# A change to a kernel

A Trainium2 kernel in raw Bass. Each change is traced through the code before it is run; then its result is given, and at the end why.

## The inputs

From the reference program:

~~~python
kernel_name = 'mk_gnn_ffn_d1_gnn_r8_0d0028'
~~~

The reference program's inputs, by name, type and shape:

~~~text
x: float32 [1250, 512]
src: int32 [20000]
dst: int32 [20000]
L0_gnn_W_l: float32 [512, 512]
L0_gnn_b_l: float32 [512]
L0_gnn_W_r: float32 [512, 512]
L0_gnn_gamma: float32 [512]
L0_gnn_beta: float32 [512]
L0_ffn_gate_w: float32 [4, 512]
L0_ffn_gate_b: float32 [4]
L0_ffn_ln1_w: float32 [4, 512]
L0_ffn_ln1_b: float32 [4, 512]
L0_ffn_in_proj_w: float32 [4, 1536, 512]
L0_ffn_in_proj_b: float32 [4, 1536]
L0_ffn_out_proj_w: float32 [4, 512, 512]
L0_ffn_out_proj_b: float32 [4, 512]
L0_ffn_ln2_w: float32 [4, 512]
L0_ffn_ln2_b: float32 [4, 512]
L0_ffn_mlp_w1: float32 [4, 256, 512]
L0_ffn_mlp_b1: float32 [4, 256]
L0_ffn_mlp_w2: float32 [4, 512, 256]
L0_ffn_mlp_b2: float32 [4, 512]
~~~

## The kernel

This version passes the check below. Parts that the changes do not touch are left out, as marked.

~~~python
from contextlib import ExitStack
import concourse.bass as bass
from concourse import mybir
F32 = mybir.dt.float32
F16 = mybir.dt.float16
I32 = mybir.dt.int32
ALU = mybir.AluOpType
ACT = mybir.ActivationFunctionType
AX = mybir.AxisListType
N = 1250
D = 512
P = 128
TT = 125
NT = N // TT
NB = 5
BW = N // NB
# ... lines 17 to 26 stand in the diff
LW = NB * LB
DS = D + 5
# ... lines 29 to 32 left out
HD = D // H
# ... lines 34 to 49 left out
FAR = -30000.0
# ... lines 51 to 67 left out
    first = nx // 6 if nx > 4 else nx // 4
# ... lines 69 to 78 left out
def program(nc, x, src, dst, gnn_w, gnn_par, gate_w, gate_b, ew, epar_d, erow, out):
    stack = ExitStack()
    with stack:
        def sem(name):
            return stack.enter_context(nc.semaphore(name))
        def sb(name, shape, dt, where=None):
            return (where or stack).enter_context(nc.sbuf_tensor(name, shape, dt))
# ... lines 86 to 89 left out
        ident = sb("ident", [P, P], F32)
        nblocks = sb("nblocks", [1, NE], I32)
        slots = sb("slots", [TT, NT, 2], I32)
        first_n = sb("first_n", [P, NE], F32)
# ... lines 94 to 130 stand in the diff
        half = sb("half", [P, NT], F32, gnn)
        rstd = sb("rstd", [P, NT], F32, gnn)
        bn6 = sb("bn6", [P, KC, NB, 6], F32, gnn)
        bnmv = sb("bnmv", [P, KC, 2], F32, gnn)
# ... lines 135 to 143 stand in the diff
        ident_h = sb("ident_h", [P, P], F16)
        q_hi = sb("q_hi", [P, 2, LW], F16)
        k_hi = sb("k_hi", [P, 2, LW], F16)
# ... lines 147 to 167 left out
        before = sb("before", [TT, 2, NE, NT], F32, route)
# ... lines 169 to 212 left out
        pp, sbk, stb, pvb = banks[0:2], banks[2:4], banks[4:6], banks[6:8]
        s_x = [sem(f"s_xin{t}") for t in range(NT)]
        s_edges = sem("s_edges")
        s_gw = sem("s_gw")
# ... lines 217 to 250 stand in the diff
        s_hT = sem("s_hT")
        s_bn = sem("s_bn")
        s_bnr = sem("s_bnr")
# ... lines 254 to 260 stand in the diff
        s_routed = sem("s_routed")
        s_epar = sem("s_epar")
        s_ep = sem("s_ep")
        s_pair = sem("s_pair")
        s_idle = sem("s_idle")
# ... lines 266 to 271 left out
        s_nr = [sem(f"s_nr{b}") for b in range(NB)]
# ... lines 273 to 322 left out
        s_rpch = sem("s_rpch")
        s_logit = sem("s_logit")
# ... lines 325 to 333 stand in the diff
        def _(sp):
            def load_piece(e, p):
                if isinstance(e, int):
                    if p >= WB:
                        sp.wait_ge(s_elo, p - WB + 1)
                    rows_of_e = ew[e:e + 1, :, :]
                else:
                    rows_of_e = ew[bass.ds(nc.s_assert_within(e, 0, NE - 1), 1), :, :]
# ... lines 342 to 357 stand in the diff
            sp.dma_start(gate[:, :], gate_w.partition_broadcast(TT)).then_inc(s_gate, 16)
            sp.dma_start(gate_bias[:, :], gate_b.partition_broadcast(TT)).then_inc(s_gate, 16)
            for p in range(QKV_P):
                load_piece(0, p)
            sp.wait_ge(s_marks, 1)
            sp.dma_start(marks_dram, marks[:, :, :, :]).then_inc(s_marksout, 16)
            sp.wait_ge(s_x2out, 16 * NT)
            sp.wait_ge(s_marksout, 16)
            sp.wait_ge(s_scat, 16 * (2 * NT + 2 * NE))
            sp.sem_inc(s_routed, 1)
            sp.dma_start(epar[:, :, :], epar_d).then_inc(s_epar, 16)
            sp.wait_ge(s_nblocks, 1)
            sp.wait_ge(s_econst, 9)
# ... lines 371 to 392 left out
            with sp.Fori(0, NE) as e:
                sp.wait_ge(s_fin, e + 1)
# ... lines 395 to 399 left out
        def _(pool):
            def low_weights(e, p):
                cols = slice(p * WP, (p + 1) * WP)
                pool.wait_ge(s_ehi, e * NWP + (p + 1))
                nc.gpsimd.tensor_tensor(w16[:, 1, cols], w_stage[:, p % WB, :], w16[:, 0, cols],
# ... lines 405 to 452 stand in the diff
            nc.gpsimd.memset(minus_half[:, :], -0.5).then_inc(s_rpch, 1)
            nc.gpsimd.memset(tri[:, :], 1.0).then_inc(s_rpch, 1)
            nc.gpsimd.memset(ones_r[:, :], 1.0).then_inc(s_tri, 1)
            nc.gpsimd.iota(list0[:, :, :], pattern=[[LIST, NE], [0, NT]], base=0, channel_multiplier=0,
                           allow_small_or_imprecise_dtypes=True).then_inc(s_tri, 1)
            nc.gpsimd.iota(pad_iota[:, :, :], pattern=[[LIST, NE], [P, 2]], base=0, channel_multiplier=1,
                           allow_small_or_imprecise_dtypes=True).then_inc(s_tri, 1)
            nc.gpsimd.iota(pos[:, :], pattern=[[1, LW]], base=0, channel_multiplier=0,
                           allow_small_or_imprecise_dtypes=True).then_inc(s_tri, 1)
            pool.wait_ge(s_rpch, 2)
            nc.gpsimd.affine_select(out=tri[:, :], in_=tri[:, :], compare_op=ALU.is_gt, fill=0.0,
                                    base=0, pattern=[[1, TT]], channel_multiplier=-1).then_inc(s_tri, 1)
            pool.wait_ge(s_rmv, 1)
            nc.gpsimd.tensor_tensor(rrstd[:, :], rmv[:, :, 1], minus_half[:, :], ALU.pow).then_inc(s_rr, 1)
            nc.gpsimd.memset(zeros[:, :], 0.0).then_inc(s_zero, 1)
            nc.gpsimd.iota(rows[:, :, D + 4], pattern=[[TT, NT]], base=-int(NOT_A_ROW), channel_multiplier=1,
                           allow_small_or_imprecise_dtypes=True).then_inc(s_rr, 1)
# ... lines 470 to 508 left out
            def expert_pool(e, nb):
# ... lines 510 to 571 left out
                pool.sem_inc(s_given, 1)
                for r in (taken, normed, summed, added, gathered):
                    r.settle()
            with nc.gpsimd.Fori(0, NE) as e:
                nb_e = nc.gpsimd.value_load(nblocks[0:1, bass.ds(e, 1)], min_val=1, max_val=NB)
                for nb in range(1, NB + 1):
                    with nc.gpsimd.If(nb_e == nb):
                        expert_pool(e, nb)
        @block.scalar
        def _(act):
# ... lines 582 to 633 stand in the diff
                                     scale=scale[:, c:c + 1]).then_inc(s_relu, 1)
# ... lines 635 to 641 left out
            act.sem_inc(s_taken, 2)
            act.sem_inc(s_exp, 2)
            filled = Tally(act, "act_filled", 0)
            split = Tally(act, "act_split", 2)
            divided = Tally(act, "act_divided", 1)
            act.sem_inc(s_on, 2)
# ... lines 648 to 660 left out
            def expert_act(e, nb):
# ... lines 662 to 740 left out
                for k in range(2 * ns):
                    hc, s = k // ns, k % ns
                    cn = spans[s][1]
                    act.wait_ge(s_pp, filled.at(k + 1))
                    act.wait_ge(s_split, split.at(k - 1))
                    nc.scalar.activation(t32[:, k % 2, 0:cn], pp[k % 2][:, 0:cn], ACT.Gelu,
                                         bias=ep[:, B1 + hc:B1 + hc + 1]).then_inc(s_taken, 1)
# ... lines 748 to 752 left out
            with nc.scalar.Fori(0, NE) as e:
                nb_e = nc.scalar.value_load(nblocks[0:1, bass.ds(e, 1)], min_val=1, max_val=NB)
                for nb in range(1, NB + 1):
                    with nc.scalar.If(nb_e == nb):
                        expert_act(e, nb)
# ... lines 758 to 846 stand in the diff
                if t >= 2:
                    pe.wait_ge(s_x2, t - 1)
# ... lines 849 to 855 left out
            nc.tensor.matmul(banks[0][0:TT, 0:2 * NE * NT], tri[:, :], members, start=True, stop=True).then_inc(s_pref, 1)
            nc.tensor.matmul(banks[1][:, 0:2 * NE * NT], ones_r[:, :], members, start=True, stop=True).then_inc(s_tot, 1)
# ... lines 858 to 865 left out
            split = Tally(pe, "pe_split", 2)
# ... lines 867 to 1043 left out
        def _(dve):
            chain = [0]
            def link(ins):
# ... lines 1047 to 1137 stand in the diff
            link(last)
            nc.vector.tensor_scalar(bnmv[:, :, 1], bnmv[:, :, 1], EPS, None, ALU.add).then_inc(s_bn, 1)
            dve.wait_ge(s_bnr, 1)
            link(nc.vector.tensor_tensor(scale[:, :], bnr[:, :], par[:, 1, :], ALU.mult))
            link(nc.vector.tensor_tensor(shift[:, :], bnmv[:, :, 0], scale[:, :], ALU.mult))
# ... lines 1143 to 1152 stand in the diff
                    last = nc.vector.bn_stats(rst6[:, t, :], src_rows(t)).then_inc(s_rst, 1)
# ... lines 1154 to 1157 left out
                nc.vector.tensor_scalar(rmv[:, :, 1], rmv[:, :, 1], EPS, None, ALU.add).then_inc(s_rmv, 1)
                dve.wait_ge(s_rr, stage * 2 + 1)
            dve.wait_ge(s_x2, NT)
            row_stats(lambda t: x2[:, t, :], 0)
            for t in range(NT):
                nc.vector.tensor_scalar(rows[:, t, 0:D], x2[:, t, :], rmv[:, t, 0:1], rrstd[:, t:t + 1],
                                        ALU.subtract, ALU.mult).then_inc(s_xf, 1)
# ... lines 1165 to 1488 left out
def kernel(**inputs):
# ... lines 1490 to 1495 left out
    def by_chunk(w):
        w = w.transpose(0, 2, 1)
        return w.reshape(NE, -1, P, w.shape[2]).transpose(0, 2, 1, 3).reshape(NE, P, -1)
# ... lines 1499 to 1506 stand in the diff
        'gate_w': a['L0_ffn_gate_w'],
        'gate_b': a['L0_ffn_gate_b'].reshape(1, NE),
# ... lines 1509 to 1525 left out
~~~

## The check

Each version is built for the chip and then run in the instruction-level simulator with its race detector on. The run must end, and the outputs must be finite and agree with the reference within bounds. A version can fail by a data race, a semaphore race, a deadlock, NaN or inf, wrong values, a read of memory that it has not written, or a refusal by the build. The simulator fills memory that was never written with NaN and refuses most reads of bytes that still belong to an earlier tile.

## Change 1, to the kernel above

~~~diff
--- before.py
+++ after.py
@@ -17,10 +17,14 @@
 KC = D // P
 E_EDGES = 20000
 NCH = E_EDGES // TT
-G = 8
+G = 2
 NG = NCH // G
-GS = 5
-GH = G // 2
+NEST = 16
+RING = 4
+NA = N + 2
+ROWS16 = 112
+Y_EARLY = 5
+Y_BESIDE = ((5, 6, 7), (8, 9))
 EPS = 1e-5
 NE = 4
 LB = 256
@@ -94,37 +98,36 @@
         x2_mem = sb("x2_mem", [P, NTL * DS], F32)
         x2 = x2_mem[0:TT, 0:NT * D].rearrange("p (t d) -> p t d", t=NT)
         w_raw = x2_mem[:, 0:2 * KC * D]
+        x2_rows = x2_mem[0:TT, 0:NT * D]
         banks = [stack.enter_context(nc.psum_tensor(f"bank{i}", [P, 512], F32)) for i in range(8)]
         gnn = ExitStack()
         big = sb("big", [P, NT * D], F32, gnn)
         xn = big[0:TT, :].rearrange("p (t d) -> p t d", t=NT)
         h_gnn = big[:, 0:KC * N].rearrange("p (c n) -> p c n", c=KC)
-        xn_hi = sb("xn_hi", [TT, NT, D], F16, gnn)
-        xn_lo = sb("xn_lo", [TT, NT, D], F16, gnn)
         xnT_hi = sb("xnT_hi", [P, KC, N], F16, gnn)
         xnT_lo = sb("xnT_lo", [P, KC, N], F16, gnn)
+        y_hi = sb("y_hi", [TT, NT, D], F16, gnn)
+        y_lo = sb("y_lo", [TT, NT, D], F16, gnn)
         at_hi = sb("at_hi", [TT, NT, N], F16, gnn)
         at_lo = sb("at_lo", [TT, NT, N], F16, gnn)
-        onehot = sb("onehot", [P, 2 * KC * N], F16, gnn)
-        oh_src = onehot[0:TT, :].rearrange("p (v g n) -> p v g n", v=2, g=GH)
-        agg = onehot[:, :].rearrange("p (h c n) -> p h c n", h=2, c=KC)
-        oh_dst = sb("oh_dst", [TT, 2, GH, TT], F16, gnn)
+        oh_src = sb("oh_src", [TT, RING, G, NA], F16, gnn)
+        oh_dst = sb("oh_dst", [TT, RING, G, TT], F16, gnn)
         iota = sb("iota", [TT, N], F16, gnn)
-        edge_i = sb("edge_i", [TT, 2, NCH], I32, gnn)
-        edge = sb("edge", [TT, 2, NCH], F32, gnn)
-        a_row = sb("a_row", [TT, 2, N], F32, gnn)
-        a_turn = sb("a_turn", [TT, 2, 4 * TT], F32, gnn)
+        edge_i = sb("edge_i", [TT, 2, G, NG], I32, gnn)
+        edge = sb("edge", [TT, 2, G, 2 * NG], F32, gnn)
+        a_row = sb("a_row", [TT, NA], F32, gnn)
+        a_turn = sb("a_turn", [TT, 3, 4 * TT], F32, gnn)
         w_hi = sb("w_hi", [P, 2, KC, D], F16, gnn)
         w_lo = sb("w_lo", [P, 2, KC, D], F16, gnn)
         par = sb("par", [P, 3, KC], F32, gnn)
-        span = sb("span", [P, 2, NG], F32, gnn)
-        span_all = sb("span_all", [P, 2, NG], F32, gnn)
-        tile0 = sb("tile0", [1, NT, NG], F32, gnn)
-        meet_f = sb("meet_f", [1, 2, NT, NG], F32, gnn)
+        reach = sb("reach", [NG, 2], F32, gnn)
+        tile_lo = sb("tile_lo", [NG, NT], F32, gnn)
+        g_up = sb("g_up", [NG, 1], F32, gnn)
+        g_down = sb("g_down", [NG, 1], F32, gnn)
+        meet_f = sb("meet_f", [NG, 2, NT], F32, gnn)
+        meet_v = sb("meet_v", [NG, 2, NT], F32, gnn)
+        meet_c = sb("meet_c", [2 * NT, 1], F32, gnn)
         meets = sb("meets", [1, 2, NT], I32, gnn)
-        edge_to = sb("edge_to", [1, 2, NT], F32, gnn)
-        g1 = sb("g1", [1, NG], F32, gnn)
-        ones_h = sb("ones_h", [TT, P], F16, gnn)
         zrow = sb("zrow", [1, 640], F16, gnn)
         st6 = sb("st6", [P, NT, 6], F32, gnn)
         mv = sb("mv", [P, NT, 2], F32, gnn)
@@ -135,9 +138,8 @@
         bnr = sb("bnr", [P, KC], F32, gnn)
         scale = sb("scale", [P, KC], F32, gnn)
         shift = sb("shift", [P, KC], F32, gnn)
-        rc = sb("rc", [P, 2, BW], F32, gnn)
-        agg_f = sb("agg_f", [P, 2, BW], F32, gnn)
-        x_again = sb("x_again", [TT, 2, D], F32, gnn)
+        rc = sb("rc", [TT, 2], F32, gnn)
+        minus_one = sb("minus_one", [TT, 1], F32, gnn)
         gnn.close()
         w_stage = sb("w_stage", [P, WB, WP], F32)
         w16 = sb("w16", [P, 2, WCOLS], F16)
@@ -217,34 +219,38 @@
         s_par = sem("s_par")
         s_id = sem("s_id")
         s_const = sem("s_const")
+        s_ones = sem("s_ones")
         s_mv = sem("s_mv")
         s_rstd = sem("s_rstd")
         s_xn = sem("s_xn")
-        s_xhi = sem("s_xhi")
-        s_xlo = sem("s_xlo")
         s_whi = sem("s_whi")
         s_wlo = sem("s_wlo")
         s_xt = sem("s_xt")
         s_xthi = sem("s_xthi")
         s_xtlo = sem("s_xtlo")
-        s_span = sem("s_span")
-        s_span_all = sem("s_span_all")
+        s_y1 = sem("s_y1")
+        s_yhi = sem("s_yhi")
+        s_ylo = sem("s_ylo")
+        s_edge = sem("s_edge")
+        s_edgeT = sem("s_edgeT")
+        s_reach = sem("s_reach")
+        s_meetv = sem("s_meetv")
+        s_meetT = sem("s_meetT")
+        s_meetc = sem("s_meetc")
+        s_meetR = sem("s_meetR")
         s_meets = sem("s_meets")
         s_dch = sem("s_dch")
-        s_oh = [sem(f"s_oh{v}") for v in range(2)]
-        s_ohused = [sem(f"s_ohused{v}") for v in range(2)]
+        s_oh = sem("s_oh")
+        s_ohused = sem("s_ohused")
         s_arow = sem("s_arow")
         s_acopy = sem("s_acopy")
+        s_rc0 = sem("s_rc0")
+        s_rc1 = sem("s_rc1")
+        s_gw1 = sem("s_gw1")
+        s_ascale = sem("s_ascale")
         s_at = sem("s_at")
         s_athi = sem("s_athi")
         s_atlo = sem("s_atlo")
-        s_cnt = sem("s_cnt")
-        s_rc = sem("s_rc")
-        s_sum = sem("s_sum")
-        s_aggf = sem("s_aggf")
-        s_agghi = sem("s_agghi")
-        s_agglo = sem("s_agglo")
-        s_rc0 = sem("s_rc0")
         s_st = sem("s_st")
         s_bn6 = sem("s_bn6")
         s_h = sem("s_h")
@@ -254,7 +260,7 @@
         s_scale = sem("s_scale")
         s_relu = sem("s_relu")
         s_back = sem("s_back")
-        s_xagain = [sem(f"s_xagain{i}") for i in range(2)]
+        s_xagain = sem("s_xagain")
         s_x2 = sem("s_x2")
         s_x2out = sem("s_x2out")
         s_pch = sem("s_pch")
@@ -325,9 +331,10 @@
         w_r = w_raw.rearrange("p (m c n) -> p m c n", m=2, c=KC)
         x_t = x.rearrange("(t p) d -> p t d", p=TT)
         out_t = out.rearrange("(t p) d -> p t d", p=TT)
-        b_at = [banks[6], banks[7]]
-        ab = [banks[0:3], banks[3:6]]
-        A_COLS = [(0, 512), (512, 512), (1024, N - 1024)]
+        b_t = [banks[6], banks[7]]
+        b_h = [banks[3], banks[4]]
+        ab = banks[0:3]
+        A_COLS = [(0, 512), (512, 512), (1024, N + 1 - 1024)]
         AT_COLS = [(0, 4), (4, 4), (8, 2)]
         block = stack.enter_context(nc.Block())
         @block.sync
@@ -342,16 +349,15 @@
                     sp.wait_ge(s_elo, e * NWP + (p - WB + 1))
                 sp.dma_start(w_stage[:, p % WB, :], rows_of_e[:, :, p * WP:(p + 1) * WP].rearrange(
                     "a p n -> (a p) n")).then_inc(s_wst[p % WB], 16)
-            sp.dma_start(edge_i[:, 0, :], src).then_inc(s_edges, 16)
-            sp.dma_start(edge_i[:, 1, :], dst).then_inc(s_edges, 16)
+            sp.dma_start(edge_i[:, 1, :, :], dst.rearrange("p (i g) -> p i g", i=G)).then_inc(s_edges, 16)
+            sp.dma_start(edge_i[:, 0, :, :], src.rearrange("p (i g) -> p i g", i=G)).then_inc(s_edges, 16)
             for t in range(NT):
-                sp.dma_start(xn[:, t, :], x_t[:, t, :]).then_inc(s_x[t], 16)
-            sp.dma_start(w_raw, gnn_w).then_inc(s_gw, 16)
+                for r in (slice(0, ROWS16), slice(ROWS16, TT)):
+                    sp.dma_start(xn[r, t, :], x_t[r, t, :]).then_inc(s_x[t], 16)
             sp.dma_start(par[:, :, :], gnn_par).then_inc(s_par, 16)
-            for t in range(NT):
-                if t >= 2:
-                    sp.wait_ge(s_x2, t - 1)
-                sp.dma_start(x_again[:, t % 2, :], x_t[:, t, :]).then_inc(s_xagain[t % 2], 16)
+            sp.wait_ge(s_wlo, 2)
+            for r in (slice(0, ROWS16), slice(ROWS16, TT)):
+                sp.dma_start(x2[r, :, :], x_t[r, :, :]).then_inc(s_xagain, 16)
             for t in range(NT):
                 sp.wait_ge(s_x2, t + 1)
                 sp.dma_start(out_t[:, t, :], x2[:, t, :]).then_inc(s_x2out, 16)
@@ -405,48 +411,46 @@
                                         ALU.subtract).then_inc(s_elo, 1)
             nc.gpsimd.memset(ident[:, :], 0.0).then_inc(s_pch, 1)
             nc.gpsimd.memset(half[:, :], -0.5).then_inc(s_pch, 1)
-            nc.gpsimd.memset(ones_h[:, :], 1.0).then_inc(s_const, 1)
-            nc.gpsimd.memset(zrow[:, :], 0.0).then_inc(s_const, 1)
-            nc.gpsimd.iota(iota[:, :], pattern=[[1, N]], base=0, channel_multiplier=0,
+            nc.gpsimd.iota(tile_lo[:, :], pattern=[[TT, NT]], base=0, channel_multiplier=0,
                            allow_small_or_imprecise_dtypes=True).then_inc(s_const, 1)
-            nc.gpsimd.iota(tile0[:, :, :], pattern=[[TT, NT], [0, NG]], base=0, channel_multiplier=0,
+            nc.gpsimd.iota(g_up[:, :], pattern=[[0, 1]], base=1, channel_multiplier=1,
                            allow_small_or_imprecise_dtypes=True).then_inc(s_const, 1)
-            nc.gpsimd.iota(g1[:, :], pattern=[[1, NG]], base=1, channel_multiplier=0,
+            nc.gpsimd.iota(g_down[:, :], pattern=[[0, 1]], base=NG, channel_multiplier=-1,
                            allow_small_or_imprecise_dtypes=True).then_inc(s_const, 1)
             pool.wait_ge(s_pch, 2)
             nc.gpsimd.affine_select(out=ident[:, :], in_=ident[:, :], compare_op=ALU.not_equal, fill=1.0,
                                     base=0, pattern=[[-1, P]], channel_multiplier=1).then_inc(s_id, 1)
-            pool.wait_ge(s_span, 1)
-            for k in range(2):
-                nc.gpsimd.partition_all_reduce(span_all[:, k, :], span[:, k, :], P,
-                                               bass.bass_isa.ReduceOp.max).then_inc(s_span_all, 1)
-            pool.wait_ge(s_mv, 1)
-            nc.gpsimd.tensor_tensor(rstd[0:TT, :], mv[0:TT, :, 1], half[0:TT, :], ALU.pow).then_inc(s_rstd, 1)
-            for t in range(NT):
-                pool.wait_ge(s_xhi, t + 1)
-                nc.gpsimd.tensor_tensor(xn_lo[:, t, :], xn[:, t, :], xn_hi[:, t, :], ALU.subtract).then_inc(s_xlo, 1)
+            nc.gpsimd.iota(iota[:, :], pattern=[[1, N]], base=0, channel_multiplier=0,
+                           allow_small_or_imprecise_dtypes=True).then_inc(s_const, 1)
+            nc.gpsimd.memset(zrow[:, :], 0.0).then_inc(s_const, 1)
+            nc.gpsimd.memset(oh_src[:, :, :, N:NA], 1.0).then_inc(s_ones, 1)
+            nc.gpsimd.memset(minus_one[:, :], -1.0).then_inc(s_rc1, 1)
+            for half_t in range(2):
+                tiles = slice(half_t * NB, (half_t + 1) * NB)
+                pool.wait_ge(s_mv, half_t + 1)
+                nc.gpsimd.tensor_tensor(rstd[0:TT, tiles], mv[0:TT, tiles, 1], half[0:TT, tiles],
+                                        ALU.pow).then_inc(s_rstd, 1)
             for m in range(2):
                 pool.wait_ge(s_whi, m + 1)
                 nc.gpsimd.tensor_tensor(w_lo[:, m, :, :], w_r[:, m, :, :], w_hi[:, m, :, :],
                                         ALU.subtract).then_inc(s_wlo, 1)
             pool.sem_inc(s_atlo, 2)
-            with nc.gpsimd.Fori(0, NT // 2) as tt:
-                for u in range(2):
-                    t = tt * 2 + u
-                    for k, (s0, sn) in enumerate(AT_COLS):
-                        pool.wait_ge(s_athi, t * 3 + (k + 3))
-                        pool.sem_inc(s_idle, 1)
-                        nc.gpsimd.tensor_tensor(at_lo[:, s0:s0 + sn, bass.ds(t * TT, TT)],
-                                                a_turn[:, (3 * u + k) % 2, 0:sn * TT].rearrange(
-                                                    "p (s n) -> p s n", s=sn),
-                                                at_hi[:, s0:s0 + sn, bass.ds(t * TT, TT)],
-                                                ALU.subtract).then_inc(s_atlo, 1)
-            pool.sem_inc(s_agglo, 2)
-            with nc.gpsimd.Fori(0, NB) as b:
-                for c in range(KC):
-                    pool.wait_ge(s_agghi, b * KC + (c + 1))
-                    nc.gpsimd.tensor_tensor(agg[:, 1, c, bass.ds(b * BW, BW)], agg_f[:, c % 2, :],
-                                            agg[:, 0, c, bass.ds(b * BW, BW)], ALU.subtract).then_inc(s_agglo, 1)
+            pool.wait_ge(s_rc1, 1)
+            with nc.gpsimd.Fori(0, NT) as t:
+                pool.wait_ge(s_acopy, t + 1)
+                pool.sem_inc(s_idle, 1)
+                nc.gpsimd.tensor_scalar(rc[:, 0:1], a_row[:, N:N + 1], 1.0, None, ALU.max).then_inc(s_rc0, 1)
+                pool.wait_ge(s_rc0, t + 1)
+                nc.gpsimd.tensor_tensor(rc[:, 1:2], rc[:, 0:1], minus_one[:, :], ALU.pow).then_inc(s_rc1, 1)
+                pool.wait_ge(s_rc1, t + 2)
+                nc.gpsimd.tensor_scalar(a_row[:, 0:N], a_row[:, 0:N], rc[:, 1:2], None, ALU.mult).then_inc(s_ascale, 1)
+                for k, (s0, sn) in enumerate(AT_COLS):
+                    pool.wait_ge(s_athi, t * 3 + (k + 1))
+                    pool.sem_inc(s_idle, 1)
+                    nc.gpsimd.tensor_tensor(at_lo[:, s0:s0 + sn, bass.ds(t * TT, TT)],
+                                            a_turn[:, k, 0:sn * TT].rearrange("p (s n) -> p s n", s=sn),
+                                            at_hi[:, s0:s0 + sn, bass.ds(t * TT, TT)],
+                                            ALU.subtract).then_inc(s_atlo, 1)
             pool.wait_ge(s_bn, 1)
             nc.gpsimd.tensor_tensor(bnr[:, :], bnmv[:, :, 1], half[:, 0:KC], ALU.pow).then_inc(s_bnr, 1)
             pool.wait_ge(s_x2, NT)
@@ -582,52 +586,56 @@
             def high_weights(e, p):
                 act.wait_ge(s_wst[p % WB], e * (16 * NWP // WB) + 16 * (p // WB + 1))
                 nc.scalar.copy(w16[:, 0, p * WP:(p + 1) * WP], w_stage[:, p % WB, :]).then_inc(s_ehi, 1)
-            act.sem_inc(s_acopy, 2)
-            act.sem_inc(s_athi, 2)
             act.sem_inc(s_hT, 2)
-            for t in range(NT):
-                act.wait_ge(s_xn, t + 1)
-                nc.scalar.copy(xn_hi[:, t, :], xn[:, t, :]).then_inc(s_xhi, 1)
-            for t in range(NT):
+            act.dma_start(w_r[:, 0, :, :].rearrange("p c n -> p (c n)"), gnn_w[:, 0:KC * D]).then_inc(s_gw, 16)
+            act.dma_start(w_r[:, 1, :, :].rearrange("p c n -> p (c n)"), gnn_w[:, KC * D:2 * KC * D]).then_inc(s_gw1, 16)
+            def high_x(t):
                 act.wait_ge(s_xt, t + 1)
                 nc.scalar.copy(xnT_hi[:, :, t * TT:(t + 1) * TT],
-                               banks[6 + t % 2][:, 0:KC * TT].rearrange("p (c n) -> p c n", c=KC)).then_inc(s_xthi, 1)
-            act.wait_ge(s_gw, 16)
-            for m in range(2):
-                nc.scalar.copy(w_hi[:, m, :, :], w_r[:, m, :, :]).then_inc(s_whi, 1)
-            def copy_rows(t, u):
+                               b_t[t % 2][:, 0:KC * TT].rearrange("p (c n) -> p c n", c=KC)).then_inc(s_xthi, 1)
+            def high_y(t):
+                act.wait_ge(s_y1, t + 1)
+                nc.scalar.copy(y_hi[:, t, :], b_h[t % 2][0:TT, :]).then_inc(s_yhi, 1)
+            def copy_rows(t):
                 act.wait_ge(s_arow, t + 1)
                 for k, (c0, cn) in enumerate(A_COLS):
-                    last = nc.scalar.copy(a_row[:, u, c0:c0 + cn], ab[u][k][0:TT, 0:cn])
+                    last = nc.scalar.copy(a_row[:, c0:c0 + cn], ab[k][0:TT, 0:cn])
                 last.then_inc(s_acopy, 1)
-            def high_counts(t, u):
+            def high_counts(t):
                 for k, (s0, sn) in enumerate(AT_COLS):
-                    r = (3 * u + k) % 2
-                    transposed, split = t * 3 + (k + 1), t * 3 + (k + 1)
+                    transposed, split = t * 3 + (k + 1), t * 3 + k
                     act.wait_ge(s_at, transposed)
                     act.wait_ge(s_atlo, split)
-                    nc.scalar.copy(a_turn[:, r, 0:sn * TT], b_at[r][0:TT, 0:sn * TT])
+                    nc.scalar.copy(a_turn[:, k, 0:sn * TT], b_t[k % 2][0:TT, 0:sn * TT])
                     nc.scalar.copy(at_hi[:, s0:s0 + sn, bass.ds(t * TT, TT)],
-                                   b_at[r][0:TT, 0:sn * TT].rearrange("p (s n) -> p s n", s=sn)
+                                   b_t[k % 2][0:TT, 0:sn * TT].rearrange("p (s n) -> p s n", s=sn)
                                    ).then_inc(s_athi, 1)
-            copy_rows(0, 0)
-            with nc.scalar.Fori(0, NT // 2 - 1) as tt:
+            def features(b, cs):
+                for c in cs:
+                    act.wait_ge(s_h, b * KC + (c + 1))
+                    nc.scalar.activation(h_gnn[:, c, bass.ds(b * BW, BW)], b_h[c % 2][:, 0:BW], ACT.Identity,
+                                         bias=par[:, 0, c:c + 1]).then_inc(s_hT, 1)
+            act.wait_ge(s_gw, 16)
+            nc.scalar.copy(w_hi[:, 0, :, :], w_r[:, 0, :, :]).then_inc(s_whi, 1)
+            for t in range(NT):
+                high_x(t)
+                if 1 <= t <= Y_EARLY:
+                    high_y(t - 1)
+                if t == 5:
+                    act.wait_ge(s_gw1, 16)
+                    nc.scalar.copy(w_hi[:, 1, :, :], w_r[:, 1, :, :]).then_inc(s_whi, 1)
+            for t, ys in enumerate(Y_BESIDE):
+                copy_rows(t)
+                for k in ys:
+                    high_y(k)
+                high_counts(t)
+            act.wait_ge(s_par, 16)
+            with nc.scalar.Fori(1, NB) as b:
                 for u in range(2):
-                    copy_rows(tt * 2 + u + 1, 1 - u)
-                    high_counts(tt * 2 + u, u)
-            copy_rows(NT - 1, 1)
-            high_counts(NT - 2, 0)
-            high_counts(NT - 1, 1)
-            with nc.scalar.Fori(0, NB) as b:
-                for c in range(KC):
-                    act.wait_ge(s_aggf, b * KC + (c + 3))
-                    nc.scalar.copy(agg[:, 0, c, bass.ds(b * BW, BW)], agg_f[:, c % 2, :]).then_inc(s_agghi, 1)
-            act.wait_ge(s_par, 16)
-            with nc.scalar.Fori(0, NB) as b:
-                for c in range(KC):
-                    act.wait_ge(s_h, b * KC + (c + 1))
-                    nc.scalar.activation(h_gnn[:, c, bass.ds(b * BW, BW)], banks[c % 2][:, 0:BW], ACT.Identity,
-                                         bias=par[:, 0, c:c + 1]).then_inc(s_hT, 1)
+                    copy_rows(b * 2 + u)
+                    features(b - 1, (2 * u, 2 * u + 1))
+                    high_counts(b * 2 + u)
+            features(NB - 1, range(KC))
             act.wait_ge(s_scale, 1)
             for c in range(KC):
                 nc.scalar.activation(h_gnn[:, c, :], h_gnn[:, c, :], ACT.Relu, bias=shift[:, c:c + 1],
@@ -758,89 +766,105 @@
         @block.tensor
         def _(pe):
             pe.wait_ge(s_id, 1)
-            for t in range(NT):
+            pe.wait_ge(s_edge, 1)
+            for i in range(G):
+                last = nc.tensor.transpose(banks[0][0:NG, i * TT:(i + 1) * TT], edge[:, 1, i, 0:NG], ident[0:TT, 0:TT])
+            last.then_inc(s_edgeT, 1)
+            pe.wait_ge(s_meetv, 1)
+            nc.tensor.transpose(banks[1][0:2 * NT, 0:NG], meet_v[:, :, :].rearrange("p k t -> p (k t)"),
+                                ident[0:NG, 0:NG]).then_inc(s_meetT, 1)
+            pe.wait_ge(s_meetc, 1)
+            nc.tensor.transpose(banks[2][0:1, 0:2 * NT], meet_c[:, :], ident[0:2 * NT, 0:2 * NT]).then_inc(s_meetR, 1)
+            def turn_x(t):
                 pe.wait_ge(s_xn, t + 1)
                 if t >= 2:
                     pe.wait_ge(s_xtlo, t - 1)
                 for c in range(KC):
-                    last = nc.tensor.transpose(banks[6 + t % 2][:, c * TT:(c + 1) * TT],
+                    last = nc.tensor.transpose(b_t[t % 2][:, c * TT:(c + 1) * TT],
                                                xn[:, t, c * P:(c + 1) * P], ident[0:TT, 0:TT])
                 last.then_inc(s_xt, 1)
+            def project_y(t):
+                pe.wait_ge(s_xtlo, t + 1)
+                if t >= 2:
+                    pe.wait_ge(s_ylo, t - 1)
+                mine = slice(t * TT, (t + 1) * TT)
+                for k, (a, w) in enumerate([(xnT_hi, w_hi), (xnT_lo, w_hi), (xnT_hi, w_lo)]):
+                    for j in range(KC):
+                        last = nc.tensor.matmul(b_h[t % 2][0:TT, :], a[:, j, mine], w[:, 0, j, :],
+                                                start=(k == 0 and j == 0), stop=(k == 2 and j == KC - 1))
+                last.then_inc(s_y1, 1)
+            for t in range(NT):
+                turn_x(t)
+                if t == 1:
+                    pe.wait_ge(s_wlo, 1)
+                if 1 <= t <= Y_EARLY:
+                    project_y(t - 1)
             pe.wait_ge(s_const, 5)
+            pe.wait_ge(s_ones, 1)
             pe.wait_ge(s_meets, 1)
             filled = pe.alloc_register("pe_filled")
             pe.reg_mov(filled, 1)
-            def count_rows(t, u):
-                pe.wait_ge(s_acopy, t + 1)
+            def count_rows(t):
+                first = nc.tensor.value_load(meets[0:1, 0, bass.ds(t, 1)], min_val=0, max_val=NG)
+                end = nc.tensor.value_load(meets[0:1, 1, bass.ds(t, 1)], min_val=0, max_val=NG)
+                if not isinstance(t, int) or t >= 1:
+                    pe.wait_ge(s_acopy, t)
                 for k, (c0, cn) in enumerate(A_COLS):
-                    nc.tensor.matmul(ab[u][k][0:TT, 0:cn], zrow[0:1, 0:TT], zrow[0:1, 0:cn], start=True, stop=True,
+                    nc.tensor.matmul(ab[k][0:TT, 0:cn], zrow[0:1, 0:TT], zrow[0:1, 0:cn], start=True, stop=True,
                                      skip_group_check=True)
-                first = nc.tensor.value_load(meets[0:1, 0, bass.ds(t, 1)], min_val=0, max_val=2 * NG)
-                end = nc.tensor.value_load(meets[0:1, 1, bass.ds(t, 1)], min_val=0, max_val=NG)
-                with nc.tensor.Fori(0, NG // GS) as gs:
-                    with nc.tensor.If((gs * GS + GS > first) & (gs * GS < end)):
-                        for gi in range(GS):
-                            g = gs * GS + gi
-                            with nc.tensor.If((g >= first) & (g < end)):
-                                fill = nc.tensor.snap(filled)
-                                for v in range(2):
-                                    pe.wait_ge(s_oh[v], fill)
-                                    for i in range(GH):
-                                        for k, (c0, cn) in enumerate(A_COLS):
-                                            last = nc.tensor.matmul(ab[u][k][0:TT, 0:cn], oh_dst[:, v, i, :],
-                                                                    oh_src[:, v, i, c0:c0 + cn], start=False,
-                                                                    stop=True, skip_group_check=True)
-                                    last.then_inc(s_ohused[v], 1)
-                                pe.reg_add(filled, filled, 1)
-                nc.tensor.matmul(ab[u][0][0:TT, 0:1], zrow[0:1, 0:TT], zrow[0:1, 0:1], start=False, stop=True,
+                def group(block, j):
+                    with nc.tensor.If(first + (block * NEST + j) < end):
+                        fill = nc.tensor.snap(filled)
+                        slot = fill % RING
+                        pe.wait_ge(s_oh, fill)
+                        for i in range(G):
+                            for k, (c0, cn) in enumerate(A_COLS):
+                                last = nc.tensor.matmul(ab[k][0:TT, 0:cn], oh_dst[:, bass.ds(slot, 1), i, :],
+                                                        oh_src[:, bass.ds(slot, 1), i, c0:c0 + cn], start=False,
+                                                        stop=True, skip_group_check=True)
+                        last.then_inc(s_ohused, 1)
+                        pe.reg_add(filled, filled, 1)
+                        if j + 1 < NEST:
+                            group(block, j + 1)
+                with nc.tensor.Fori(0, NG // NEST) as block:
+                    group(block, 0)
+                nc.tensor.matmul(ab[0][0:TT, 0:1], zrow[0:1, 0:TT], zrow[0:1, 0:1], start=False, stop=True,
                                  skip_group_check=True).then_inc(s_arow, 1)
-            def turn_rows(t, u):
-                pe.wait_ge(s_acopy, t + 3)
+            def turn_rows(t):
+                pe.wait_ge(s_ascale, t + 1)
                 for k, (s0, sn) in enumerate(AT_COLS):
-                    pe.wait_ge(s_athi, t * 3 + (k + 1))
+                    pe.wait_ge(s_athi, t * 3 + k)
                     for s in range(sn):
-                        last = nc.tensor.transpose(b_at[(3 * u + k) % 2][0:TT, s * TT:(s + 1) * TT],
-                                                   a_row[:, u, (s0 + s) * TT:(s0 + s + 1) * TT], ident[0:TT, 0:TT])
+                        last = nc.tensor.transpose(b_t[k % 2][0:TT, s * TT:(s + 1) * TT],
+                                                   a_row[:, (s0 + s) * TT:(s0 + s + 1) * TT], ident[0:TT, 0:TT])
                     last.then_inc(s_at, 1)
-            pe.wait_ge(s_xtlo, NT)
-            count_rows(0, 0)
-            with nc.tensor.Fori(0, NT // 2 - 1) as tt:
+            def combine(b, cs):
+                pe.wait_ge(s_atlo, b * 6 + 8)
+                for c in cs:
+                    pe.wait_ge(s_hT, b * KC + (c + 1))
+                    feats = slice(c * P, (c + 1) * P)
+                    for k, (w, a) in enumerate([(w_hi, xnT_hi), (w_lo, xnT_hi), (w_hi, xnT_lo)]):
+                        for j in range(KC):
+                            nc.tensor.matmul(b_h[c % 2][:, 0:BW], w[:, 1, j, feats], a[:, j, bass.ds(b * BW, BW)],
+                                             start=(k == 0 and j == 0), stop=False)
+                    for k, (w, a) in enumerate([(y_hi, at_hi), (y_lo, at_hi), (y_hi, at_lo)]):
+                        for j in range(NT):
+                            last = nc.tensor.matmul(b_h[c % 2][:, 0:BW], w[:, j, feats], a[:, j, bass.ds(b * BW, BW)],
+                                                    start=False, stop=(k == 2 and j == NT - 1))
+                    last.then_inc(s_h, 1)
+            for t, ys in enumerate(Y_BESIDE):
+                count_rows(t)
+                for k in ys:
+                    project_y(k)
+                turn_rows(t)
+            pe.wait_ge(s_wlo, 2)
+            pe.wait_ge(s_ylo, NT)
+            with nc.tensor.Fori(1, NB) as b:
                 for u in range(2):
-                    count_rows(tt * 2 + u + 1, 1 - u)
-                    turn_rows(tt * 2 + u, u)
-            count_rows(NT - 1, 1)
-            turn_rows(NT - 2, 0)
-            turn_rows(NT - 1, 1)
-            pe.wait_ge(s_xlo, NT)
-            pe.wait_ge(s_atlo, 3 * NT + 2)
-            with nc.tensor.Fori(0, NB) as b:
-                pe.wait_ge(s_rc, b + 1)
-                for k, m in enumerate([at_hi, at_lo]):
-                    for s in range(NT):
-                        last = nc.tensor.matmul(banks[2][:, 0:BW], ones_h[:, :], m[:, s, bass.ds(b * BW, BW)],
-                                                start=(k == 0 and s == 0), stop=(k == 1 and s == NT - 1))
-                last.then_inc(s_cnt, 1)
-                for c in range(KC):
-                    pe.wait_ge(s_aggf, b * KC + (c + 1))
-                    for k, (w, m) in enumerate([(xn_hi, at_hi), (xn_lo, at_hi), (xn_hi, at_lo)]):
-                        for s in range(NT):
-                            last = nc.tensor.matmul(banks[c % 2][:, 0:BW], w[:, s, c * P:(c + 1) * P],
-                                                    m[:, s, bass.ds(b * BW, BW)],
-                                                    start=(k == 0 and s == 0), stop=(k == 2 and s == NT - 1))
-                    last.then_inc(s_sum, 1)
-            pe.wait_ge(s_wlo, 2)
-            pe.wait_ge(s_agglo, NB * KC + 2)
-            with nc.tensor.Fori(0, NB) as b:
-                for c in range(KC):
-                    pe.wait_ge(s_hT, b * KC + (c + 1))
-                    for m, (hi, lo) in enumerate([(agg[:, 0], agg[:, 1]), (xnT_hi, xnT_lo)]):
-                        for k, (w, a) in enumerate([(w_hi, hi), (w_lo, hi), (w_hi, lo)]):
-                            for j in range(KC):
-                                last = nc.tensor.matmul(banks[c % 2][:, 0:BW], w[:, m, j, c * P:(c + 1) * P],
-                                                        a[:, j, bass.ds(b * BW, BW)],
-                                                        start=(m == 0 and k == 0 and j == 0),
-                                                        stop=(m == 1 and k == 2 and j == KC - 1))
-                    last.then_inc(s_h, 1)
+                    count_rows(b * 2 + u)
+                    combine(b - 1, (2 * u, 2 * u + 1))
+                    turn_rows(b * 2 + u)
+            combine(NB - 1, range(KC))
             for t in range(NT):
                 if t == 0:
                     pe.wait_ge(s_relu, KC)
@@ -1047,91 +1071,98 @@
                 chain[0] += 1
                 ins.then_inc(s_dch, 1)
                 dve.wait_ge(s_dch, chain[0])
-            dve.sem_inc(s_aggf, 2)
-            dve.sem_inc(s_rc, 1)
-            link(nc.vector.memset(span[:, :, :], FAR))
             dve.wait_ge(s_edges, 32)
-            link(nc.vector.tensor_copy(edge[:, :, :], edge_i[:, :, :]))
-            by_group = edge[:, 1, :].rearrange("p (g i) -> p g i", g=NG)
-            nc.vector.tensor_reduce(span[0:TT, 0, :], by_group, AX.X, ALU.max)
-            link(nc.vector.tensor_reduce(span[0:TT, 1, :], by_group, AX.X, ALU.min, negate=True))
-            dve.sem_inc(s_span, 1)
-            for t in range(NT):
-                dve.wait_ge(s_x[t], 16)
-                nc.vector.bn_stats(st6[0:TT, t, :], xn[:, t, :]).then_inc(s_st, 1)
-            for t in range(NT):
-                dve.wait_ge(s_st, t + 1)
-                last = nc.vector.bn_aggr(mv[0:TT, t, :], st6[0:TT, t, :])
-            link(last)
-            nc.vector.tensor_scalar(mv[0:TT, :, 1], mv[0:TT, :, 1], EPS, None, ALU.add).then_inc(s_mv, 1)
-            dve.wait_ge(s_span_all, 2)
-            dve.wait_ge(s_const, 5)
-            hi_all = span_all[0:1, 0, :].unsqueeze(1).broadcast_to([1, NT, NG])
-            lo_all = span_all[0:1, 1, :].unsqueeze(1).broadcast_to([1, NT, NG])
-            nc.vector.tensor_tensor(meet_f[:, 0], hi_all, tile0[:, :, :], ALU.is_ge)
-            link(nc.vector.tensor_tensor(meet_f[:, 1], lo_all, tile0[:, :, :], ALU.add))
-            link(nc.vector.tensor_scalar(meet_f[:, 1], meet_f[:, 1], float(-(TT - 1)), None, ALU.is_ge))
-            link(nc.vector.tensor_tensor(meet_f[:, 0], meet_f[:, 0], meet_f[:, 1], ALU.mult))
-            g_next = g1[0:1, :].unsqueeze(1).broadcast_to([1, NT, NG])
-            link(nc.vector.scalar_tensor_tensor(meet_f[:, 1], g_next, float(-(NG + 1)), meet_f[:, 0],
-                                                ALU.add, ALU.mult))
-            nc.vector.tensor_reduce(edge_to[:, 0, :], meet_f[:, 1], AX.X, ALU.min)
-            link(nc.vector.tensor_tensor(meet_f[:, 0], meet_f[:, 0], g_next, ALU.mult))
-            link(nc.vector.tensor_reduce(edge_to[:, 1, :], meet_f[:, 0], AX.X, ALU.max))
-            link(nc.vector.tensor_scalar(edge_to[:, 0, :], edge_to[:, 0, :], float(NG), None, ALU.add))
-            nc.vector.tensor_copy(meets[:, :, :], edge_to[:, :, :]).then_inc(s_meets, 1)
-            dve.wait_ge(s_rstd, 1)
-            for t in range(NT):
-                nc.vector.tensor_scalar(xn[:, t, :], xn[:, t, :], mv[0:TT, t, 0:1], rstd[0:TT, t:t + 1],
-                                        ALU.subtract, ALU.mult).then_inc(s_xn, 1)
-            for t in range(NT):
+            nc.vector.tensor_copy(edge[:, :, :, 0:NG], edge_i[:, :, :, :]).then_inc(s_edge, 1)
+            dve.wait_ge(s_edgeT, 1)
+            seen = banks[0][0:NG, 0:G * TT]
+            nc.vector.tensor_reduce(reach[:, 0:1], seen, AX.X, ALU.max).then_inc(s_reach, 1)
+            nc.vector.tensor_reduce(reach[:, 1:2], seen, AX.X, ALU.min).then_inc(s_reach, 1)
+            dve.wait_ge(s_const, 3)
+            dve.wait_ge(s_reach, 2)
+            nc.vector.tensor_scalar(meet_f[:, 0, :], tile_lo[:, :], reach[:, 0:1], None, ALU.is_le)
+            link(nc.vector.tensor_scalar(meet_f[:, 1, :], tile_lo[:, :], float(TT - 1), reach[:, 1:2], ALU.add,
+                                         ALU.is_ge))
+            nc.vector.scalar_tensor_tensor(meet_v[:, 0, :], meet_f[:, 0, :], g_down[:, 0:1], meet_f[:, 1, :],
+                                           ALU.mult, ALU.mult)
+            link(nc.vector.scalar_tensor_tensor(meet_v[:, 1, :], meet_f[:, 0, :], g_up[:, 0:1], meet_f[:, 1, :],
+                                                ALU.mult, ALU.mult))
+            dve.sem_inc(s_meetv, 1)
+            def row_moments(half_t):
+                tiles = slice(half_t * NB, (half_t + 1) * NB)
+                for t in range(half_t * NB, (half_t + 1) * NB):
+                    dve.wait_ge(s_x[t], 32)
+                    nc.vector.bn_stats(st6[0:TT, t, :], xn[:, t, :]).then_inc(s_st, 1)
+                for t in range(half_t * NB, (half_t + 1) * NB):
+                    dve.wait_ge(s_st, t + 1)
+                    last = nc.vector.bn_aggr(mv[0:TT, t, :], st6[0:TT, t, :])
+                link(last)
+                nc.vector.tensor_scalar(mv[0:TT, tiles, 1], mv[0:TT, tiles, 1], EPS, None, ALU.add).then_inc(s_mv, 1)
+            def normalise(half_t):
+                dve.wait_ge(s_rstd, half_t + 1)
+                for t in range(half_t * NB, (half_t + 1) * NB):
+                    nc.vector.tensor_scalar(xn[:, t, :], xn[:, t, :], mv[0:TT, t, 0:1], rstd[0:TT, t:t + 1],
+                                            ALU.subtract, ALU.mult).then_inc(s_xn, 1)
+            row_moments(0)
+            dve.wait_ge(s_meetT, 1)
+            nc.vector.tensor_reduce(meet_c[:, :], banks[1][0:2 * NT, 0:NG], AX.X, ALU.max).then_inc(s_meetc, 1)
+            normalise(0)
+            dve.wait_ge(s_meetR, 1)
+            nc.vector.tensor_scalar(meets[:, 0, :], banks[2][0:1, 0:NT], -1.0, float(NG), ALU.mult, ALU.add)
+            nc.vector.tensor_copy(meets[:, 1, :], banks[2][0:1, NT:2 * NT])
+            row_moments(1)
+            normalise(1)
+            def low_x(t):
                 dve.wait_ge(s_xthi, t + 1)
                 cols = slice(t * TT, (t + 1) * TT)
                 nc.vector.tensor_tensor(xnT_lo[:, :, cols],
-                                        banks[6 + t % 2][:, 0:KC * TT].rearrange("p (c n) -> p c n", c=KC),
+                                        b_t[t % 2][:, 0:KC * TT].rearrange("p (c n) -> p c n", c=KC),
                                         xnT_hi[:, :, cols], ALU.subtract).then_inc(s_xtlo, 1)
-            dve.wait_ge(s_meets, 1)
-            for v in range(2):
-                dve.sem_inc(s_ohused[v], 1)
+            def low_y(t):
+                dve.wait_ge(s_yhi, t + 1)
+                nc.vector.tensor_tensor(y_lo[:, t, :], b_h[t % 2][0:TT, :], y_hi[:, t, :],
+                                        ALU.subtract).then_inc(s_ylo, 1)
+            for t in range(NT):
+                low_x(t)
+                if 1 <= t <= Y_EARLY:
+                    low_y(t - 1)
+            dve.sem_inc(s_ohused, RING)
+            dve.wait_ge(s_const, 5)
             filled = dve.alloc_register("dve_filled")
             dve.reg_mov(filled, 1)
             def one_hots(t):
-                first = nc.vector.value_load(meets[0:1, 0, bass.ds(t, 1)], min_val=0, max_val=2 * NG)
+                first = nc.vector.value_load(meets[0:1, 0, bass.ds(t, 1)], min_val=0, max_val=NG)
                 end = nc.vector.value_load(meets[0:1, 1, bass.ds(t, 1)], min_val=0, max_val=NG)
-                with nc.vector.Fori(0, NG // GS) as gs:
-                    with nc.vector.If((gs * GS + GS > first) & (gs * GS < end)):
-                        for gi in range(GS):
-                            g = gs * GS + gi
-                            with nc.vector.If((g >= first) & (g < end)):
-                                fill = nc.vector.snap(filled)
-                                for v in range(2):
-                                    dve.wait_ge(s_ohused[v], fill)
-                                    for i in range(GH):
-                                        c = g * G + (v * GH + i)
-                                        nc.vector.tensor_scalar(oh_src[:, v, i, :], iota[:, :],
-                                                                edge[:, 0, bass.ds(c, 1)], None, ALU.is_equal)
-                                        last = nc.vector.tensor_scalar(oh_dst[:, v, i, :],
-                                                                       iota[:, bass.ds(t * TT, TT)],
-                                                                       edge[:, 1, bass.ds(c, 1)], None, ALU.is_equal)
-                                    last.then_inc(s_oh[v], 1)
-                                dve.reg_add(filled, filled, 1)
-            with nc.vector.Fori(0, NT) as t:
-                one_hots(t)
-            with nc.vector.Fori(0, NB) as b:
-                dve.wait_ge(s_cnt, b + 1)
-                nc.vector.tensor_scalar(rc[:, 0, :], banks[2][:, 0:BW], 1.0, None, ALU.max).then_inc(s_rc0, 1)
-                dve.wait_ge(s_rc0, b + 1)
-                nc.vector.reciprocal(rc[:, 1, :], rc[:, 0, :]).then_inc(s_rc, 1)
-                dve.wait_ge(s_rc, b + 2)
-                for c in range(KC):
-                    dve.wait_ge(s_sum, b * KC + (c + 1))
-                    dve.wait_ge(s_agglo, b * KC + (c + 1))
-                    nc.vector.tensor_tensor(agg_f[:, c % 2, :], banks[c % 2][:, 0:BW], rc[:, 1, :],
-                                            ALU.mult).then_inc(s_aggf, 1)
-            with nc.vector.Fori(0, NB) as b:
+                def group(block, j):
+                    g = first + (block * NEST + j)
+                    with nc.vector.If(g < end):
+                        fill = nc.vector.snap(filled)
+                        slot = fill % RING
+                        dve.wait_ge(s_ohused, fill)
+                        for i in range(G):
+                            nc.vector.tensor_scalar(oh_src[:, bass.ds(slot, 1), i, 0:N].rearrange("p a n -> p (a n)"),
+                                                    iota[:, :], edge[:, 0, i, bass.ds(g, 1)], None, ALU.is_equal)
+                            last = nc.vector.tensor_scalar(oh_dst[:, bass.ds(slot, 1), i, :].rearrange("p a n -> p (a n)"),
+                                                           iota[:, bass.ds(t * TT, TT)],
+                                                           edge[:, 1, i, bass.ds(g, 1)], None, ALU.is_equal)
+                        last.then_inc(s_oh, 1)
+                        dve.reg_add(filled, filled, 1)
+                        if j + 1 < NEST:
+                            group(block, j + 1)
+                with nc.vector.Fori(0, NG // NEST) as block:
+                    group(block, 0)
+            def column_moments(b):
                 for c in range(KC):
                     dve.wait_ge(s_hT, b * KC + (c + 3))
                     nc.vector.bn_stats(bn6[:, c, bass.ds(b, 1), :], h_gnn[:, c, bass.ds(b * BW, BW)]).then_inc(s_bn6, 1)
+            for t, ys in enumerate(Y_BESIDE):
+                one_hots(t)
+                for k in ys:
+                    low_y(k)
+            with nc.vector.Fori(1, NB) as b:
+                one_hots(b * 2)
+                one_hots(b * 2 + 1)
+                column_moments(b - 1)
+            column_moments(NB - 1)
             dve.wait_ge(s_bn6, NB * KC)
             for c in range(KC):
                 last = nc.vector.bn_aggr(bnmv[:, c, :], bn6[:, c, :, :].rearrange("p b s -> p (b s)"))
@@ -1143,10 +1174,9 @@
             nc.vector.tensor_tensor(shift[:, :], par[:, 2, :], shift[:, :], ALU.subtract).then_inc(s_scale, 1)
             for t in range(NT):
                 dve.wait_ge(s_back, t + 1)
-                dve.wait_ge(s_xagain[t % 2], 16 * (t // 2 + 1))
                 if t == 0:
-                    dve.wait_ge(s_wlo, 2)
-                nc.vector.tensor_tensor(x2[:, t, :], banks[2 + t % 2][0:TT, :], x_again[:, t % 2, :],
+                    dve.wait_ge(s_xagain, 32)
+                nc.vector.tensor_tensor(x2[:, t, :], banks[2 + t % 2][0:TT, :], x2[:, t, :],
                                         ALU.add).then_inc(s_x2, 1)
             def row_stats(src_rows, stage):
                 for t in range(NT):
@@ -1499,8 +1529,8 @@
     a = {k: _np.asarray(v) for k, v in inputs.items()}
     lay = {
         'x': a['x'],
-        'src': a['src'].reshape(NCH, TT).T,
-        'dst': a['dst'].reshape(NCH, TT).T,
+        'src': a['src'].reshape(NG, G, TT).transpose(2, 1, 0).reshape(TT, NCH),
+        'dst': a['dst'].reshape(NG, G, TT).transpose(2, 1, 0).reshape(TT, NCH),
         'gnn_w': _np.concatenate([a[k].T.reshape(KC, P, D).transpose(1, 0, 2).reshape(P, KC * D)
                                   for k in ('L0_gnn_W_l', 'L0_gnn_W_r')], 1),
         'gnn_par': _np.stack([chunked(a[k]) for k in ('L0_gnn_b_l', 'L0_gnn_gamma', 'L0_gnn_beta')], 1),
~~~

### Trace

1. The diff, hunk by hunk.
- Constants: `G = 2`, so NCH = 160 and NG = 80. New are NEST = 16, RING = 4, NA = 1252, ROWS16, Y_EARLY and Y_BESIDE. GS and GH go.
- SBUF: xn_hi/xn_lo become y_hi/y_lo; onehot and agg become the ring oh_src. a_row becomes single, a_turn triple. New meet tables; agg_f, x_again, span and tile0 go. rc shrinks.
- Semaphores: the s_oh and s_ohused lists become single. New are s_y1, s_yhi, s_ylo, s_edge, s_edgeT, s_reach, s_meetv, s_meetT, s_meetc, s_meetR, s_rc0/s_rc1, s_gw1, s_ascale and s_ones. s_meets stays.
- Banks: b_t = 6,7; b_h = 3,4; ab = 0..2.
- SP: loads are split in two, and x is reloaded into x2 after s_wlo 2.
- Pool: new iotas, halved rstd, and a loop that scales a_row and forms at_lo.
- ACT: weight DMAs, high_x, high_y, copy_rows, high_counts, features.
- PE: edge and meet transposes, project_y, count_rows with nested Ifs, combine.
- DVE: meet computation, halved moments, ring one-hots, column_moments.
- Host: src/dst order.

2. Space. oh_src is 4*2*1252*2 = 20032 B against 20000 B for onehot; oh_dst stays at 2000 B. edge grows 1280 B and a_turn 2000 B. a_row loses 4992 B, x_again 4096 B, and rc and agg_f about 4000 B. y_hi/y_lo equal the xn pair. The GNN area shrinks, so space closes.

3. Edge layout. Is chunk (g,i) placed consistently? The host gives column `i*NG + g` through `transpose(2, 1, 0)`, and the DMA views it as `"p (i g) -> p i g"`. DVE copies it into `edge[:, :, :, 0:NG]`, after `dve.wait_ge(s_edges, 32)` with two DMAs of 16. PE transposes `edge[:, 1, i, 0:NG]`, which is [125,80] to [80,125] in bank 0 at columns 0 and 125. Index 1 is dst, and the SP line sends dst to index 1. This is consistent.

4. Meet table. `tile_lo`, `g_up` and `g_down` are Pool's first three s_const increments, and DVE waits for 3. The two reduces give s_reach 2, which is waited for. For a group g that meets tile t, meet_v holds NG-g and g+1. Their maxima over groups, after the second transpose, turn into first = NG - max(NG-g) and end = max(g+1). These are correct, with first = 80 and end = 0 for no meeting. Operands: DVE reads one PSUM tensor per instruction, and each transpose lands in PSUM from partition 0. The chain DVE s_edge, PE s_edgeT, DVE s_meetv, PE s_meetT, DVE s_meetc, PE s_meetR, DVE has each increment printed: `dve.sem_inc(s_meetv, 1)` follows a link, `.then_inc(s_meetc, 1)` sits on the reduce, and so on. It runs.

5. Writers of meets. `nc.vector.tensor_scalar(meets[:, 0, :], banks[2]...)` and `nc.vector.tensor_copy(meets[:, 1, :], banks[2][0:1, NT:2 * NT])` carry no then_inc. The old last write was `nc.vector.tensor_copy(meets[:, :, :], edge_to[:, :, :]).then_inc(s_meets, 1)`, which is deleted. Who then raises s_meets? The lines after the copy are `row_moments(1)` and `normalise(1)`. The first raises s_st, s_dch and s_mv; the second raises s_xn. low_x raises s_xtlo, low_y s_ylo, then `dve.sem_inc(s_ohused, RING)` follows, and group raises s_oh. None names s_meets.

6. Could another engine raise it? Pool's replaced block raises s_const, s_id, s_ones, s_rc0, s_rc1, s_rstd, s_wlo, s_idle, s_ascale and s_atlo. ACT's raises s_hT, s_gw, s_gw1, s_xthi, s_yhi, s_acopy, s_athi and s_whi. SP's raises DMA semaphores. The only remaining printed use is `pe.wait_ge(s_meets, 1)`. Unprinted lines were in the passing code, where DVE's copy supplied the value after the meet computation; an unseen increment to this semaphore elsewhere is unlikely. The printed lines leave the wait without an increment.

7. Does PE reach that wait? turn_x(0) needs s_xn 1, from normalise(0), which needs s_rstd 1 from Pool and s_mv 1. After turn_x(1), `pe.wait_ge(s_wlo, 1)` needs Pool to pass `s_mv` 2. DVE's row_moments(1) needs only s_x and s_meetR, which precede turn_x on PE, so no cycle forms. ACT copies w_hi 0 before high_x(0), so s_whi 1 arrives. At t = 2, s_xtlo 1 comes from low_x(0). project_y(0) to project_y(4) run at t = 1..5; at t = 5, project_y(4) needs s_ylo 3, whose chain high_y(2), low_y(2) is ahead of it in both queues. ACT's t == 5 copy waits on its own DMA. turn_x(9) needs s_xtlo 8. `pe.wait_ge(s_const, 5)` and s_ones 1 are Pool memsets and iotas with no late waits before them. PE therefore arrives at s_meets and stops there.

8. What follows on the other engines? DVE: one_hots(0) fills with fill = 1..4 against s_ohused = 4 at slots 1, 2, 3, 0, then fill 5 waits for s_ohused 5, which only PE's `last.then_inc(s_ohused, 1)` gives. ACT waits in copy_rows(0) for s_arow 1. Pool waits for s_acopy 1. SP waits for s_x2 1. All four depend on PE.

9. Could a race be met first? DVE's own value_load of meets has no direct wait. The two meets writes precede bn_aggr, whose s_dch link in row_moments(1) is waited on; the Trainium skill states that VectorE's queue is strict FIFO, and the linked instruction is a later one on that queue. That still leaves a possible complaint about the meets write against the register load, though several Vector instructions and waits stand between. On PE the read of meets is never executed. Bank 2 is read by DVE, and PE's next write to it lies behind the stuck wait, so no bank collision arises there. Banks 3, 4, 6 and 7 are handed over by s_yhi/s_ylo and s_xthi/s_xtlo.

10. Later places, briefly. w_raw aliases x2; the reload waits for s_wlo 2, and w_lo is the last reader after w_hi. oh_src's column N:NA is set by Pool's s_ones and never rewritten, since DVE writes 0:N. In the tail, Pool's `s_rc1` thresholds t+2 allow for the memset's 1. features and combine stay within step with s_hT's start of 2. None of these is reached by PE.

11. Weighing. The certain fault on every schedule is that s_meets lost its only visible increment while PE still waits for 1. Work before it completes, and then all engines wait on PE. A race report on meets is only possible. The forecast is a hang at `pe.wait_ge(s_meets, 1)`.

Verdict before the run: it deadlocks (chance of passing: 3 in 100).

### Result

The version deadlocked.

~~~text
DeadlockException: Deadlock detected!
simulate(): machine quiescent with 11 timeline(s) still parked — deadlock:
  The program has branches, so an instruction said to be still to come may never run.
  Core 0: PE is stuck at I-8140 (RegisterMove, just before kernel.py:808): s_meets (Sem134) is 0 and must be >= 1. Nothing found on this core adds to it.
  Core 0: SP is stuck at I-79 (DMACopy, kernel.py:363): s_x2 (Sem157) is 0 and must be >= 1. DVE I-27815 (TensorTensor, kernel.py:1179) would add 1, but comes 737 instructions after I-36915, where DVE is stuck; 9 more instructions would add to it.
  Core 0: DVE is stuck at I-36915 (FusedRegOps, just before kernel.py:1142): s_ohused (Sem137) is 4 and must be >= 5. PE I-8231 (Matmult, kernel.py:822) would add 1, but comes 27 instructions after I-8140, where PE is stuck; 63 more instructions would add to it.
  Core 0: PL is stuck at I-947 (EventSemaphore, just before kernel.py:442): s_acopy (Sem139) is 0 and must be >= 1. A
~~~

## Trying a fix

Steps 5 and 8 found this fault. PE I-8140 is parked with s_meets (Sem134) at 0, needing 1, and DVE I-36915 with s_ohused at 4, needing 5. The `tensor_copy` into meets must raise s_meets; DVE's own deleted wait must return before its `value_load`.

~~~diff
--- before.py
+++ after.py
@@ -1109,5 +1109,5 @@
             dve.wait_ge(s_meetR, 1)
             nc.vector.tensor_scalar(meets[:, 0, :], banks[2][0:1, 0:NT], -1.0, float(NG), ALU.mult, ALU.add)
-            nc.vector.tensor_copy(meets[:, 1, :], banks[2][0:1, NT:2 * NT])
+            nc.vector.tensor_copy(meets[:, 1, :], banks[2][0:1, NT:2 * NT]).then_inc(s_meets, 1)
             row_moments(1)
             normalise(1)
@@ -1126,4 +1126,5 @@
                 if 1 <= t <= Y_EARLY:
                     low_y(t - 1)
+            dve.wait_ge(s_meets, 1)
             dve.sem_inc(s_ohused, RING)
             dve.wait_ge(s_const, 5)
~~~

The copy is the later of the two writes of meets and the last read of bank 2, so its increment lets PE load complete bounds and clear that bank. DVE's wait comes after its own copy and closes no cycle. No space is added. The risk is a hidden fault in the ring, the a_row loop or combine, none of which has run to the end; their printed counts match on recount, so a pass is likely. Chance of passing: 88 in 100.

The patched version passed the check.

The pass confirms that the increment on the copy frees PE and that the loops behind it keep within the check, though no chip ran the patched version. The patch cures the fault and gives up no part of the change. "must return" is too strong for DVE's wait: `row_moments(1)` already waits on a later Vector instruction, and no run tested that hunk alone. "the last read of bank 2" holds only until ACT's `copy_rows(0)`.

## Why change 1 failed

The rule comes from the code and the message: a `wait_ge` for 1 or more passes only if something raises its semaphore. Before the change, the DVE copy into the whole of `meets` carried `.then_inc(s_meets, 1)`, which protected both PE's bounds and DVE's own. A chip would hang too: the Trainium skill's page on debugging hangs names unsatisfiable semaphore waits as a cause.

The trace in hindsight. The forecast was right. Step 5 decided it by finding the deleted increment and no successor, and step 8 predicted the stops of DVE, SP and Pool. One slip: step 1 lists `s_rc0` among the new semaphores, but the diff only moves it; nothing rests on that. Step 6 leaned on unprinted lines when it argued that no other increment exists; the message settles that. Step 9's doubt about DVE's `value_load` of `meets` did not come true: the failing run, which has no `dve.wait_ge(s_meets, 1)`, got past DVE's first loads, since DVE is parked on `s_ohused` behind them, and reported no race before the deadlock. Of the later places of step 10, the failing run got past SP's reload of `x2`, since SP is parked on `s_x2` behind it, and DVE wrote the first fills of `oh_src`; Pool's scaling of `a_row`, `features` and `combine` were not reached. The patched version ran through them all and passed.

To carry over. When a rewrite replaces the instruction that carried a semaphore's only increment, look for each remaining wait on that semaphore and name the new instruction that raises it; if two writes replace one, the increment and the count waited for must cover both, for example by a count for each or by an increment on the later write of an in-order queue.
